# A change to a kernel

A Trainium2 kernel in Tile for eight cores. Each change is traced through the code before it is run; then its result is given, and at the end why.

## The inputs

From the reference program:

~~~python
kernel_name = 'mk_sandwich_d1_jaxref_r4_4ada02'
~~~

The reference program's inputs, by name, type and shape, before any split over the cores:

~~~text
L0_attn_x: bfloat16 [2, 2048, 256]
L0_attn_g: bfloat16 [1]
L0_attn_uv_w: bfloat16 [1152, 256]
L0_attn_gamma: bfloat16 [2, 128]
L0_attn_beta: bfloat16 [2, 128]
L0_attn_w_rel: bfloat16 [511]
L0_attn_o_w: bfloat16 [256, 512]
L0_attn_res_scale: bfloat16 [256]
L0_ffn_gate_weight: bfloat16 [32, 256]
L0_ffn_e_score_correction_bias: bfloat16 [32]
L0_ffn_experts_gate_up: bfloat16 [32, 256, 256]
L0_ffn_experts_down: bfloat16 [32, 256, 128]
L0_ffn_shared_gate_w: bfloat16 [256, 256]
L0_ffn_shared_up_w: bfloat16 [256, 256]
L0_ffn_shared_down_w: bfloat16 [256, 256]
~~~

## The kernel

This version passes the check below.

~~~python
import numpy as np
import ml_dtypes
from contextlib import ExitStack
from concourse import mybir, bass
from concourse.libnrt import PhysicalAddress, get_dma_mask_from_physical, logical_to_physical_core_id
BF = mybir.dt.bfloat16
F = mybir.dt.float32
AF = mybir.ActivationFunctionType
OP = mybir.AluOpType
AX = mybir.AxisListType
L, D, E, S, NE, I, T = 2048, 256, 512, 128, 32, 128, 512
P = 128
NEG = -1e30
CT = ((0,), (1,), (2,), (3,))
CN = (128, 128, 128, 128)
def input_shard_spec():
    return {"L0_attn_x": ("core_a", ("core_b", "hbm"), None)}
def _rope_table():
    half = S // 2
    freq = (10000.0 ** (np.arange(half) / half)).astype(np.float32)
    pos = np.arange(L, dtype=np.float32)
    ang = (pos[:, None] * freq[None]).astype(np.float32).astype(np.float64)
    c, s = np.cos(ang), np.sin(ang)
    t = np.concatenate([c, s], 1).reshape(4, 4, P, 128)
    return np.ascontiguousarray(t.transpose(0, 2, 1, 3)).reshape(4, P, 512).astype(ml_dtypes.bfloat16)
def _targets(arm):
    me = arm.logical % 4
    out = []
    for d in range(1, 4):
        dst = logical_to_physical_core_id(arm.logical - me + (me ^ d), arm.node_id_4, trn_type="TRN2")
        mask = get_dma_mask_from_physical(arm.pa.phys, dst)
        assert mask == 0xFFFF and dst // 8 == arm.pa.phys // 8
        out.append((dst, mask))
    return out
def kernel(tc, ins, outs):
    nc = tc.nc
    cs_d = nc.inline_tensor(_rope_table(), name="ropetab")
    eye = np.eye(P).astype(ml_dtypes.bfloat16)
    id_d = nc.inline_tensor(eye, name="eye")
    flag_d = nc.inline_tensor(np.repeat(np.array([[0.0], [0.0], [0.0], [1.0]] * 2, dtype=np.float32), P, 1), name="qflag")
    rev_d = nc.dram_tensor("wext", [1024], BF)
    comb_d = [nc.dram_tensor("combd%d" % i, [NE, n], BF) for i, n in enumerate(CN)]
    xb = ins["L0_attn_x"][0]
    uvw = ins["L0_attn_uv_w"]
    pid = nc.scalar.partition_id()
    quarter = nc.scalar.snap(pid % 4)
    def bcast1(ap, n):
        return ap.rearrange("(o a) -> o a", o=1).to_broadcast([P, n])
    with ExitStack() as es:
        cst = es.enter_context(tc.tile_pool(name="cst", bufs=1))
        work = es.enter_context(tc.tile_pool(name="work", bufs=2))
        work3 = es.enter_context(tc.tile_pool(name="work3", bufs=4))
        psA = es.enter_context(tc.tile_pool(name="psA", bufs=4, space=bass.MemoryType.PSUM))
        psB = es.enter_context(tc.tile_pool(name="psB", bufs=2, space=bass.MemoryType.PSUM))
        psC = es.enter_context(tc.tile_pool(name="psC", bufs=2, space=bass.MemoryType.PSUM))
        def bankA(dt=F):
            return psA.tile([P, 512 if dt == F else 1024], dt, name="bankA", tag="bankA")
        def bankB(dt=F):
            return psB.tile([P, 512 if dt == F else 1024], dt, name="bankB", tag="bankB")
        def bankC(dt=F):
            return psC.tile([P, 512 if dt == F else 1024], dt, name="bankC", tag="bankC")
        uvT = cst.tile([P, 2, 1152], BF, name="uvT")
        xo = cst.tile([P, 4, D], BF, name="xo")
        csq = cst.tile([P, 4, 128], BF, name="csq")
        ident = cst.tile([P, P], BF, name="ident")
        gb = cst.tile([P, 2, 2, S], BF, name="gb")
        gsc = cst.tile([P, 1], BF, name="gsc")
        w510 = cst.tile([P, 1], BF, name="w510")
        flg = cst.tile([P, 1], F, name="flg")
        rsc = cst.tile([P, D], BF, name="rsc")
        ebias = cst.tile([P, NE], BF, name="ebias")
        Tb = cst.tile([P, 4, 512], BF, name="Tb", tag="Tb")
        w8 = cst.tile([P, 8], BF, name="w8")
        xv = xb.rearrange("(t p) h -> p t h", p=P)
        nc.sync.dma_start(out=xo[:, 0:2, :], in_=xv[:, 0:2, :])
        nc.sync.dma_start(out=xo[:, 2:4, :], in_=xv[:, 2:4, :])
        nc.sync.dma_start_transpose(out=uvT[:, :, 512:1152], in_=uvw[512:1152, :])
        nc.sync.dma_start_transpose(out=uvT[:, :, 0:512], in_=uvw[0:512, :])
        nc.gpsimd.dma_start(out=gsc[:], in_=bcast1(ins["L0_attn_g"][:], 1))
        nc.gpsimd.dma_start(out=gb[:, 0], in_=ins["L0_attn_gamma"][:, :].rearrange("(o a) s -> o a s", o=1).to_broadcast([P, 2, S]))
        nc.gpsimd.dma_start(out=gb[:, 1], in_=ins["L0_attn_beta"][:, :].rearrange("(o a) s -> o a s", o=1).to_broadcast([P, 2, S]))
        nc.scalar.dma_start(out=ident[:], in_=id_d[:, :])
        nc.scalar.dma_start(out=w510[:], in_=bcast1(ins["L0_attn_w_rel"][510:511], 1))
        nc.scalar.dma_start(out=csq[:], in_=cs_d[bass.ds(quarter, 1), :, :].rearrange("o p (t s) -> p (o t) s", t=4))
        nc.scalar.dma_start(out=flg[:], in_=flag_d[bass.ds(pid, 1), :].rearrange("o p -> p o"))
        nc.sync.dma_start(out=rsc[:], in_=bcast1(ins["L0_attn_res_scale"][:], D))
        nc.sync.dma_start(out=ebias[:], in_=bcast1(ins["L0_ffn_e_score_correction_bias"][:], NE))
        owT = cst.tile([P, 4, D], BF, name="owT")
        gtT = cst.tile([P, 2, NE], BF, name="gtT")
        sgT = cst.tile([P, 2, 256], BF, name="sgT")
        suT = cst.tile([P, 2, 256], BF, name="suT")
        sdT = cst.tile([P, 2, 256], BF, name="sdT")
        guT = cst.tile([P, 2, 8192], BF, name="guT")
        dnT = cst.tile([P, 8192], BF, name="dnT")
        def late_loads():
            guf = ins["L0_ffn_experts_gate_up"][:, :, :].rearrange("e i h -> (e i) h")
            dnf = ins["L0_ffn_experts_down"][:, :, :].rearrange("e h i -> (e h) i")
            def gu(c):
                r = slice(c * 2048, (c + 1) * 2048)
                nc.sync.dma_start_transpose(out=guT[:, :, r], in_=guf[r, :])
            def dn(c):
                r = slice(c * 2048, (c + 1) * 2048)
                nc.sync.dma_start_transpose(out=dnT[:, r].rearrange("p (o f) -> p o f", o=1), in_=dnf[r, :])
            nc.sync.dma_start_transpose(out=owT[:], in_=ins["L0_attn_o_w"][:, :])
            nc.sync.dma_start_transpose(out=gtT[:], in_=ins["L0_ffn_gate_weight"][:, :])
            gu(0)
            nc.sync.dma_start_transpose(out=sgT[:], in_=ins["L0_ffn_shared_gate_w"][:, :])
            nc.sync.dma_start_transpose(out=suT[:], in_=ins["L0_ffn_shared_up_w"][:, :])
            gu(1)
            gu(2)
            nc.sync.dma_start_transpose(out=sdT[:], in_=ins["L0_ffn_shared_down_w"][:, :])
            gu(3)
            for c in range(4):
                dn(c)
        mhalf = cst.tile([P, 8], F, name="mhalf")
        ones = cst.tile([P, P], BF, name="ones")
        nc.vector.memset(ones[:], 1.0)
        isq = float(1.0 / np.sqrt(np.float32(S)))
        bk = cst.tile([P, 1], F, name="bk")
        wf = cst.tile([P, 1], F, name="wf")
        cnt = [0]
        def small(n):
            cnt[0] += 1
            return cst.tile([P, n], F, name="sm%d" % cnt[0])
        def stats(srcs):
            n = len(srcs)
            cnt[0] += 1
            mv = cst.tile([P, n, 2], F, name="mv%d" % cnt[0])
            st = work.tile([P, n, 6], F, name="bnst%d" % n)
            for k, s in enumerate(srcs):
                nc.vector.bn_stats(st[:, k, :], s)
            for k in range(n):
                nc.vector.bn_aggr(mv[:, k, :], st[:, k, :])
            return mv
        def rms_scale(var, n):
            a, b, r = small(n), small(n), small(n)
            nc.vector.tensor_scalar(a[:], var, scalar1=1e-5, scalar2=1e-10, op0=OP.add, op1=OP.mult)
            nc.vector.tensor_tensor(a[:], a[:], var, op=OP.max)
            nc.gpsimd.tensor_tensor(b[:], a[:], mhalf[:, 0:n], op=OP.pow)
            nc.vector.tensor_scalar(r[:], b[:], scalar1=gsc[:, 0:1], scalar2=None, op0=OP.mult)
            return r
        def ln_scale(var, n):
            a, r = small(n), small(n)
            nc.vector.tensor_scalar(a[:], var, scalar1=1e-5, scalar2=None, op0=OP.add)
            nc.gpsimd.tensor_tensor(r[:], a[:], mhalf[:, 0:n], op=OP.pow)
            return r
        def shift(mv, r, n):
            b = small(n)
            nc.vector.scalar_tensor_tensor(b[:], mv[:, :, 0], -1.0, r[:], op0=OP.mult, op1=OP.mult)
            return b
        def normed(out, src, r, b, k):
            nc.scalar.activation(out, src, AF.Identity, scale=r[:, k:k + 1], bias=b[:, k:k + 1])
        def weave(*lists):
            lists = [list(l) for l in lists]
            while any(lists):
                for l in lists:
                    if l:
                        l.pop(0)()
        def rope(m, cs_, a, n, r1):
            g_ = gb[:, 0, a:a + 1, :].to_broadcast([P, n, S])
            b_ = gb[:, 1, a:a + 1, :].to_broadcast([P, n, S])
            r2 = work.tile([P, n, S], BF, name="roper2%d" % n)
            c_ = cs_[:, :, 0:64].rearrange("p t (o s) -> p t o s", o=1).to_broadcast([P, n, 2, 64])
            s_ = cs_[:, :, 64:128].rearrange("p t (o s) -> p t o s", o=1).to_broadcast([P, n, 2, 64])
            r0 = work.tile([P, n, S], BF, name="roper0%d" % n)
            mv = r0[:].rearrange("p t (o s) -> p t o s", o=2)
            tt = nc.vector.tensor_tensor
            return [
                lambda: tt(r0[:], m[:], g_, op=OP.mult),
                lambda: tt(r0[:], r0[:], b_, op=OP.add),
                lambda: tt(r1[:].rearrange("p t (o s) -> p t o s", o=2), mv, c_, op=OP.mult),
                lambda: tt(r2[:].rearrange("p t (o s) -> p t o s", o=2), mv, s_, op=OP.mult),
                lambda: tt(r1[:, :, 0:64], r1[:, :, 0:64], r2[:, :, 64:128], op=OP.subtract),
                lambda: tt(r1[:, :, 64:128], r1[:, :, 64:128], r2[:, :, 0:64], op=OP.add),
            ]
        def flip(r1, out, n=4, act=False):
            pt = bankA(BF)
            for t in range(n):
                nc.tensor.transpose(pt[:, t * P:(t + 1) * P], r1[:, t, :], ident)
            if act:
                nc.scalar.copy(out, pt[:, 0:n * P])
            else:
                nc.vector.tensor_copy(out, pt[:, 0:n * P])
        kown = cst.tile([P, 512], BF, name="kown")
        krem = cst.tile([P, 3, 512], BF, name="krem")
        vown = cst.tile([P, 4, 512], BF, name="vown")
        vrem = cst.tile([P, 4, 4, 512], BF, name="vrem", tag="vrem")
        xc = cst.tile([P, 4, D], BF, name="xc")
        xcT = cst.tile([P, 4, 2, P], BF, name="xcT")
        xno = cst.tile([P, 4, D], BF, name="xno")
        xnoT = cst.tile([P, 2, T], BF, name="xnoT")
        qT = cst.tile([P, T], BF, name="qT")
        uT = cst.tile([P, 4, T], BF, name="uT")
        mvo = cst.tile([P, 4, 2], F, name="mvo")
        class Own:
            def __init__(self, t0, n):
                self.t0, self.n, self.sl = t0, n, slice(t0 * P, (t0 + n) * P)
            def centred(self):
                st = work.tile([P, self.n, 6], F, name="bno%d" % self.n)
                self.pt = bankA(BF)
                for t in range(self.n):
                    nc.vector.bn_stats(st[:, t, :], xo[:, t, :])
                for t in range(self.n):
                    nc.vector.bn_aggr(mvo[:, t, :], st[:, t, :])
            def shifted(self, t):
                nc.vector.tensor_scalar(xc[:, t, :], xo[:, t, :], scalar1=mvo[:, t, 0:1], scalar2=None, op0=OP.subtract)
                for h in range(2):
                    nc.tensor.transpose(self.pt[:, (2 * t + h) * P:(2 * t + h + 1) * P], xc[:, t, h * P:(h + 1) * P], ident)
            def lift(self, t, eng):
                (eng.copy if eng is nc.scalar else eng.tensor_copy)(xcT[:, t:t + 2, :, :].rearrange("p t h c -> p (t h c)"), self.pt[:, t * 256:(t + 2) * 256])
            def scale(self):
                n = self.n
                mv = mvo[:, self.t0:self.t0 + n, :]
                a, b, r = small(n), small(n), small(n)
                self.r = r
                def last():
                    nc.vector.tensor_tensor(a[:], a[:], mv[:, :, 1], op=OP.max)
                    nc.gpsimd.tensor_tensor(b[:], a[:], mhalf[:, 0:n], op=OP.pow)
                    nc.gpsimd.tensor_scalar(r[:], b[:], scalar1=gsc[:, 0:1], scalar2=None, op0=OP.mult)
                return [lambda: nc.vector.tensor_scalar(a[:], mv[:, :, 1], scalar1=1e-10, scalar2=1e-15, op0=OP.mult, op1=OP.add), last]
            def norm(self):
                def one(k):
                    t = self.t0 + k
                    nc.vector.tensor_scalar(xno[:, t, :], xo[:, t, :], scalar1=mvo[:, t, 0:1], scalar2=self.r[:, k:k + 1], op0=OP.subtract, op1=OP.mult)
                return [lambda k=k: one(k) for k in range(self.n)]
            def flipx(self):
                n = self.n
                pt = bankB(BF)
                for h in range(2):
                    for k in range(n):
                        nc.tensor.transpose(pt[:, (h * n + k) * P:(h * n + k + 1) * P], xno[:, self.t0 + k, h * P:(h + 1) * P], ident)
                nc.vector.tensor_copy(xnoT[:, :, self.sl], pt[:, 0:2 * n * P].rearrange("p (h t) -> p h t", h=2))
            def base(self):
                pq = bankA()
                n = self.n
                for k in range(n):
                    for h in range(2):
                        nc.tensor.matmul(pq[:, k * P:(k + 1) * P], xcT[:, k, h, :], uvT[:, h, 1024:1152], start=(h == 0), stop=(h == 1))
                self.b = cst.tile([P, n, S], BF, name="base")
                for k in range(n):
                    nc.scalar.activation(self.b[:, k, :], pq[:, k * P:(k + 1) * P], AF.Silu, scale=self.r[:, k:k + 1])
            def rope(self, a):
                r1 = cst.tile([P, self.n, S], BF, name="roped%d" % a)
                return r1, rope(self.b, csq, a, self.n, r1)
            def v(self, t):
                pv = bankB()
                for h in range(2):
                    nc.tensor.matmul(pv[:], xcT[:, t, h, :], uvT[:, h, 512:1024], start=(h == 0), stop=(h == 1))
                nc.scalar.activation(vown[:, t, :], pv[:], AF.Silu, scale=self.r[:, t:t + 1])
            def u(self):
                n = self.n * P
                m = 512 // n
                for e0 in range(0, 4, m):
                    pu = bankB()
                    for e in range(e0, e0 + m):
                        for h in range(2):
                            nc.tensor.matmul(pu[:, (e - e0) * n:(e - e0 + 1) * n], uvT[:, h, e * P:(e + 1) * P], xnoT[:, h, self.sl], start=(h == 0), stop=(h == 1))
                    nc.scalar.activation(uT[:, e0:e0 + m, self.sl], pu[:, 0:m * n].rearrange("p (e t) -> p e t", e=m), AF.Silu)
        xlr = cst.tile([P, 4, D], F, name="xlr")
        def residual(t0, n):
            lro = ln_scale(mvo[:, t0:t0 + n, 1], n)
            for k in range(n):
                t = t0 + k
                nc.gpsimd.tensor_scalar(xlr[:, t, :], xo[:, t, :], scalar1=mvo[:, t, 0:1], scalar2=lro[:, k:k + 1], op0=OP.subtract, op1=OP.mult)
                nc.gpsimd.tensor_tensor(xlr[:, t, :], xlr[:, t, :], rsc[:], op=OP.mult)
        class Attn:
            def __init__(self, ck):
                self.ck, self.n, self.i0 = ck, CN[ck], CT[ck][0] * P
                self.g = 512 // self.n
                self.units = (0, 1, 2, 3)
                self.av = None
                self.K = {}
            def scores(self, u):
                n, i0 = self.n, self.i0
                ps = bankC()
                b = self.units[u]
                for k in range(4):
                    o = ps[:, k * n:(k + 1) * n]
                    kk = krem[:, b - 1, k * P:(k + 1) * P] if b else kown[:, k * P:(k + 1) * P]
                    nc.tensor.matmul(o, kk, qT[:, i0:i0 + n], start=True, stop=(b != 3))
                    if b == 3:
                        hi = 511 - i0
                        lo = hi - n
                        nc.tensor.matmul(o, ident[:], Td[:, k, hi:(lo if lo >= 0 else None):-1], start=False, stop=True)
                r = work3.tile([P, 512], BF, name="rr")
                nc.scalar.activation(r[:], ps[:], AF.Relu, scale=isq, bias=bk[:, 0:1])
                K = work3.tile([P, 512], BF, name="KK")
                nc.vector.tensor_tensor(K[:], r[:], r[:], op=OP.mult)
                self.K[u] = K
            def values(self, u):
                n = self.n
                if self.av is None:
                    self.av = [bankA() for _ in range(n // P)]
                s = self.units[u]
                for k in range(4):
                    vv = vrem[:, s - 1, k, :] if s else vown[:, k, :]
                    first = u == 0 and k == 0
                    last = u == len(self.units) - 1 and k == self.g - 1
                    for e in range(4):
                        b, o = (e * n) // 512, (e * n) % 512
                        nc.tensor.matmul(self.av[b][:, o:o + n], vv[:, e * P:(e + 1) * P], self.K[u][:, k * n:(k + 1) * n],
                                         start=(first and o == 0), stop=(last and o + n == 512), skip_group_check=True)
            def finish(self):
                n, i0 = self.n, self.i0
                uo = cst.tile([P, 4, n], BF, name="uo%d" % self.ck)
                m = 512 // n
                for b in range(len(self.av)):
                    nc.vector.tensor_tensor(uo[:, m * b:m * (b + 1), :], self.av[b][:].rearrange("p (a i) -> p a i", a=m), uT[:, m * b:m * (b + 1), i0:i0 + n], op=OP.mult)
                return uo
        x1 = cst.tile([P, 4, D], F, name="x1")
        late = {}
        gms, mks = [], []
        for ck in range(len(CT)):
            gms.append(cst.tile([P, 12], F, name="gm%d" % ck))
            mks.append(cst.tile([P, NE + 2], F, name="mk%d" % ck))
        ebh = cst.tile([P, NE], F, name="ebh")
        def post(ck, uo, res):
            ts_ = CT[ck]
            t0, nt, n = ts_[0], len(ts_), CN[ck]
            po = bankB()
            for k in range(nt):
                for e in range(4):
                    nc.tensor.matmul(po[:, k * D:(k + 1) * D], uo[:, e, k * P:(k + 1) * P], owT[:, e, :], start=(e == 0), stop=(e == 3))
            y = work.tile([P, nt, D], F, name="y%d" % nt, tag="y")
            nc.vector.tensor_tensor(y[:], po[:, 0:nt * D].rearrange("p (t h) -> p t h", t=nt), xlr[:, t0:t0 + nt, :], op=OP.add)
            mv = stats([y[:, k, :] for k in range(nt)])
            ry = ln_scale(mv[:, :, 1], nt)
            yield
            z = work.tile([P, nt, D], F, name="z%d" % nt, tag="z")
            if ck:
                by = shift(mv, ry, nt)
            for k in range(nt):
                if ck:
                    normed(z[:, k, :], y[:, k, :], ry, by, k)
                else:
                    nc.vector.tensor_scalar(z[:, k, :], y[:, k, :], scalar1=mv[:, k, 0:1], scalar2=ry[:, k:k + 1], op0=OP.subtract, op1=OP.mult)
            nc.vector.tensor_tensor(x1[:, t0:t0 + nt, :], z[:], xo[:, t0:t0 + nt, :], op=OP.add)
            mv = stats([x1[:, t, :] for t in ts_])
            rz = ln_scale(mv[:, :, 1], nt)
            yield
            if ck:
                bz = shift(mv, rz, nt)
            x2 = work.tile([P, nt, D], F, name="x2%d" % nt, tag="x2")
            xh = work.tile([P, nt, D], BF, name="xh%d" % nt, tag="xh")
            xl = work.tile([P, nt, D], BF, name="xl%d" % nt, tag="xl")
            for k in range(nt):
                for o_ in (xh, x2):
                    if ck:
                        normed(o_[:, k, :], x1[:, t0 + k, :], rz, bz, k)
                    else:
                        nc.vector.tensor_scalar(o_[:, k, :], x1[:, t0 + k, :], scalar1=mv[:, k, 0:1], scalar2=rz[:, k:k + 1], op0=OP.subtract, op1=OP.mult)
            nc.vector.tensor_tensor(xl[:], x2[:], xh[:], op=OP.subtract)
            xhT = cst.tile([P, 2, n], BF, name="xhT%d" % ck)
            xlT = cst.tile([P, 2, n], BF, name="xlT%d" % ck)
            res["x"] = xhT
            yield
            pt = bankB(BF)
            for q, src in ((0, xh), (1, xl)):
                for h in range(2):
                    for k in range(nt):
                        o = (2 * q + h) * n + k * P
                        nc.tensor.transpose(pt[:, o:o + P], src[:, k, h * P:(h + 1) * P], ident)
            nc.scalar.copy(xhT[:].rearrange("p h t -> p (h t)"), pt[:, 0:2 * n])
            nc.scalar.copy(xlT[:].rearrange("p h t -> p (h t)"), pt[:, 2 * n:4 * n])
            yield
            lg = bankB()
            for k in range(nt):
                m = 0
                for src in (xhT, xlT):
                    for h in range(2):
                        nc.tensor.matmul(lg[:, k * NE:(k + 1) * NE], src[:, h, k * P:(k + 1) * P], gtT[:, h, :], start=(m == 0), stop=(m == 3))
                        m += 1
            th = work.tile([P, NE], F, name="th")
            nc.scalar.activation(th[:], lg[:, 0:NE], AF.Tanh, scale=0.5)
            sfc = work.tile([P, NE], F, name="sfc")
            nc.vector.scalar_tensor_tensor(sfc[:], th[:], 0.5, ebh[:], op0=OP.mult, op1=OP.add)
            gm, mk = gms[ck], mks[ck]
            sf4 = sfc[:].rearrange("p (g k) -> p g k", k=4)
            nc.vector.tensor_reduce(gm[:, 0:8], sf4, axis=AX.X, op=OP.max)
            g8 = work.tile([P, 8], F, name="g8")
            nc.vector.max(g8[:], gm[:, 0:8])
            nc.vector.memset(g8[:, 4:8], NEG)
            gr = work.tile([P, 12], F, name="gr")
            nc.vector.match_replace(gr[:], g8[:], gm[:], 1e30)
            nc.vector.scalar_tensor_tensor(mk[:, 0:NE].rearrange("p (g k) -> p g k", k=4),
                                           gr[:, 0:8].rearrange("p (g o) -> p g o", o=1).to_broadcast([P, 8, 4]), 1e29, sf4, op0=OP.is_ge, op1=OP.mult)
            e8 = work.tile([P, 8], F, name="e8")
            nc.vector.max(e8[:], mk[:, 0:NE])
            nc.vector.memset(e8[:, 6:8], NEG)
            er = work.tile([P, NE + 2], F, name="er")
            nc.vector.match_replace(er[:], e8[:], mk[:], 1e30)
            sco = work.tile([P, NE], F, name="sco")
            nc.vector.tensor_scalar(sco[:], th[:], scalar1=0.5, scalar2=0.5, op0=OP.mult, op1=OP.add)
            sm = work.tile([P, 1], F, name="sm")
            nc.vector.scalar_tensor_tensor(er[:, 0:NE], er[:, 0:NE], 1e29, sco[:], op0=OP.is_ge, op1=OP.mult, accum_out=sm[:])
            nc.vector.tensor_scalar(sm[:], sm[:], scalar1=1e-20, scalar2=0.4, op0=OP.add, op1=OP.mult)
            cb = work.tile([P, 1, NE], BF, name="cb")
            nc.vector.reciprocal(sm[:], sm[:])
            nc.vector.tensor_scalar(cb[:, 0, :], er[:, 0:NE], scalar1=sm[:, 0:1], scalar2=None, op0=OP.mult)
            yield
            pc = bankB(BF)
            for k in range(nt):
                nc.tensor.transpose(pc[0:NE, k * P:(k + 1) * P], cb[:, k, :], ident)
            combT = work.tile([NE, n], BF, name="combT%d" % nt, tag="combT")
            nc.vector.tensor_copy(combT[:], pc[0:NE, 0:n])
            nc.sync.dma_start(out=comb_d[ck][:, :], in_=combT[:])
            if ck < 2:
                Cb = cst.tile([P, NE, n], BF, name="Cb%d" % ck)
            else:
                if ck == 2:
                    late["Cb"] = cst.tile([P, 2, NE, n], BF, name="Cb23", tag="vrem")
                Cb = late["Cb"][:, ck - 2]
            for c in range(4):
                nc.sync.dma_start(out=Cb[:, c * 8:(c + 1) * 8, :], in_=comb_d[ck][c * 8:(c + 1) * 8, :].rearrange("(o e) t -> o e t", o=1).to_broadcast([P, 8, n]))
            res["C"] = Cb
            yield
        LAG = 15
        hpool = es.enter_context(tc.tile_pool(name="hpool", bufs=LAG + 2))
        class Moe:
            NU = (NE + 2) // 2
            def __init__(self, ck, res, on_dve):
                self.ck, self.res, self.on_dve = ck, res, on_dve
                self.acc = None
                self.h, self.pend = {}, []
            def gateup(self, u):
                x = self.res["x"]
                pg = bankA()
                for which in range(2):
                    for k in range(2):
                        m = u * 2 + k
                        o = which * 256 + k * P
                        for h in range(2):
                            if m < 2:
                                w = (sgT, suT)[which][:, h, m * P:(m + 1) * P]
                            else:
                                w = guT[:, h, (m - 2) * 256 + which * P:(m - 2) * 256 + (which + 1) * P]
                            nc.tensor.matmul(pg[:, o:o + P], w, x[:, h, :], start=(h == 0), stop=(h == 1))
                sg = work3.tile([P, 256], BF, name="sg")
                nc.scalar.activation(sg[:], pg[:, 0:256], AF.Silu)
                hT = self.h[u] = hpool.tile([P, 256], BF, name="hT")
                nc.vector.tensor_tensor(hT[:], pg[:, 256:512], sg[:], op=OP.mult)
                if u:
                    self.pend.append(u)
            def weigh(self):
                if "C" not in self.res:
                    return
                for u in self.pend:
                    eng = nc.vector if u in self.on_dve else nc.gpsimd
                    eng.tensor_tensor(self.h[u][:], self.h[u][:], self.res["C"][:, 2 * u - 2:2 * u, :].rearrange("p e t -> p (e t)"), op=OP.mult)
                self.pend = []
            def down(self, u):
                assert u not in self.pend
                if self.acc is None:
                    self.acc = bankC()
                for k in range(2):
                    m = u * 2 + k
                    dw = sdT[:, m, :] if m < 2 else dnT[:, (m - 2) * 256:(m - 1) * 256]
                    nc.tensor.matmul(self.acc[:, 0:D], self.h[u][:, k * P:(k + 1) * P], dw, start=(m == 0), stop=(m == NE + 1))
        outf = outs[0][:, :, :].rearrange("b l h -> (b l) h")
        GT = ((0, 1), (2,), (3,))
        yos = [cst.tile([P, len(t), D], BF, name="yo%d" % i) for i, t in enumerate(GT)]
        def tail(ck, acc):
            ts_ = CT[ck]
            t0, nt = ts_[0], len(ts_)
            a3 = acc[:, 0:nt * D].rearrange("p (t h) -> p t h", t=nt)
            mv = stats([a3[:, k, :] for k in range(nt)])
            rf = ln_scale(mv[:, :, 1], nt)
            yield
            z = work.tile([P, nt, D], F, name="z%d" % nt, tag="z")
            for k in range(nt):
                nc.vector.tensor_scalar(z[:, k, :], a3[:, k, :], scalar1=mv[:, k, 0:1], scalar2=rf[:, k:k + 1], op0=OP.subtract, op1=OP.mult)
            yo = yos[max(ck - 1, 0)][:, ck % 2 if ck < 2 else 0, :].rearrange("p (t h) -> p t h", t=1)
            nc.vector.tensor_tensor(yo, z[:], x1[:, t0:t0 + nt, :], op=OP.add)
            yield
        def gather(g):
            yo, nt, t0 = yos[g], len(GT[g]), GT[g][0]
            every = cst.tile([P, 8, nt * D], BF, name="every%d" % g, tag=("every0", "Tb", "Td")[g])
            with tc.collective(replica_groups=[list(range(8))], shared_outs=[every[:]], sems=1) as cc:
                (recv,) = cc.sems
                inc = cc.remote_dma_broadcast_einops(every[:], yo[:].rearrange("p t h -> p (t h)"), remote_sem=recv, repeat="R p f -> S p R f")
                cc.wait_inc(recv, inc, acquire=[every[:]])
            for t in range(nt):
                nc.sync.dma_start(out=outf.rearrange("(r q) h -> q r h", r=8)[(t0 + t) * P:(t0 + t + 1) * P, :, :], in_=every[:, :, t * D:(t + 1) * D])
        ET = mybir.EngineType
        A = [Attn(i) for i in range(4)]
        Td = cst.tile([P, 4, 512], BF, name="Td", tag="Td")
        FRONT = {ET.PE, ET.Activation, ET.DVE, ET.Pool}
        oo = Own(0, 4)
        with tc.manual_schedule(engines=FRONT | {ET.SP}):
            table = cst.tile([P, 1], BF, name="table")
            nc.scalar.activation(table[:], ones[:, 0:1], AF.Silu)
            G, V = nc.gpsimd, nc.vector
            G.memset(mhalf[:], -0.5)
            G.tensor_copy(w8[:], w510[:, 0:1].to_broadcast([P, 8]))
            G.tensor_scalar(bk[:], w510[:], scalar1=isq, scalar2=None, op0=OP.mult)
            G.tensor_copy(wf[:], w510[:])
            nc.sync.dma_start(out=rev_d[:].rearrange("(p a) -> p a", a=8), in_=w8[:])
            nc.sync.dma_start(out=rev_d[0:511], in_=ins["L0_attn_w_rel"][:])
            nc.sync.dma_start(out=Tb[:], in_=bass.AP(tensor=rev_d, offset=0, ap=[[1, P], [128, 4], [1, 512]]))
            oo.centred()
            oo.shifted(0)
            oo.shifted(1)
            weave(oo.scale())
            oo.lift(0, nc.scalar)
            oo.shifted(2)
            oo.shifted(3)
            oo.lift(2, nc.vector)
            oo.base()
            for t in range(4):
                oo.v(t)
            kr, ops = oo.rope(1)
            weave(ops)
            flip(kr, kown[:, :], act=True)
            qr, ops = oo.rope(0)
            weave(ops)
            flip(qr, qT[:, :])
            past = cst.tile([1, 1], BF, name="past")
            G.tensor_copy(past[:], uvT[0:1, 0, 0:1])
            G.tensor_copy(past[:], uvT[0:1, 0, 512:513])
            group = tc.collective(replica_groups=[list(range(8))], shared_outs=[krem[:], vrem[:]], sems=4)
            with group as cc:
                got, passed = cc.sems[0:3], cc.sems[3]
                n_passed = cc.remote_sem_update_broadcast(passed).ins.remote_sem_inc()
                parts = [(vown[:, 0:2, :], lambda d: vrem[:, d, 0:2, :]), (kown[:, :], lambda d: krem[:, d, :]), (vown[:, 2:4, :], lambda d: vrem[:, d, 2:4, :])]
                for arm in tc.SwitchCoreId([ET.Pool], n=512):
                    to = _targets(arm)
                    for src, dst in parts:
                        for d in (1, 2, 0):
                            core, mask = to[d]
                            pa = PhysicalAddress.from_phys(core)
                            cc.remote_dma(dst(d), src, remote_sem=got[d], pid=pa.pnc, routing_id=pa.rid, dma_engine_mask=mask)
                for d in range(3):
                    cc.wait_inc(got[d], 16 * len(parts), acquire=[krem[:, d, :], vrem[:, d, :, :]])
                cc.wait_inc(passed, n_passed, acquire=[krem[:]])
            late_loads()
            weave(oo.norm())
            residual(0, 2)
            for t_ in gms + mks:
                G.memset(t_[:], NEG)
            G.tensor_scalar(ebh[:], ebias[:], scalar1=0.5, scalar2=None, op0=OP.add)
            V.tensor_scalar(Td[:], Tb[:], scalar1=wf[:, 0:1], scalar2=flg[:, 0:1], op0=OP.subtract, op1=OP.mult)
            SQ = [(a, 0) for a in A] + [(a, 1) for a in A] + [(a, u) for a in A for u in (2, 3)]
            SQ[0][0].scores(0)
            SQ[1][0].scores(0)
            for k in range(4):
                SQ[k + 2][0].scores(SQ[k + 2][1])
                SQ[k][0].values(SQ[k][1])
            oo.flipx()
            residual(2, 2)
            oo.u()
        def adv(g, n=1):
            for _ in range(n):
                next(g, None)
        with tc.manual_schedule(engines={ET.PE, ET.Pool}):
            R = [{} for _ in CT]
            G = [None] * 4
            steps = {11: [0], 12: [0], 13: [0, 1], 14: [1], 15: [0, 1, 2]}
            for k in range(4, len(SQ)):
                a, u = SQ[k]
                if k + 2 < len(SQ):
                    SQ[k + 2][0].scores(SQ[k + 2][1])
                for p_ in steps.get(k, ()):
                    adv(G[p_])
                a.values(u)
                if u == 3:
                    G[a.ck] = post(a.ck, a.finish(), R[a.ck])
            on_dve = (range(1, 17, 3), (4, 9, 14), (4, 9, 14, 15, 16), (0, 1, 2, 3, 5, 7, 9, 11, 12, 13, 14, 15, 16))
            moes = [Moe(ck, R[ck], on_dve[ck]) for ck in range(4)]
            NU = Moe.NU
            steps = {0: [0], 1: [3, 1], 2: [2, 3], 3: [1], 4: [2], 6: [0], 8: [2, 3], 10: [1, 2], 14: [3], 16: [3], 18: [2], 24: [3]}
            tails, gathers = {}, {48: 0, 64: 1}
            d = 0
            for g in range(4 * NU + LAG):
                if g < 4 * NU:
                    moes[g // NU].gateup(g % NU)
                for p_ in steps.get(g, ()):
                    adv(G[p_])
                for m in moes:
                    m.weigh()
                if g in tails:
                    adv(tails[g])
                if g in gathers:
                    gather(gathers[g])
                while d < 4 * NU and d + max(6, LAG - d // 3) <= g:
                    moes[d // NU].down(d % NU)
                    d += 1
                    if d % NU == 0 and d < 4 * NU:
                        t = tail(d // NU - 1, moes[d // NU - 1].acc)
                        tails[g + 1] = tails[g + 5] = t
            t3 = tail(3, moes[3].acc)
            adv(t3, 3)
            gather(2)
~~~

## The check

Each version is built for the chip and then run in the instruction-level simulator with its race detector on. The run must end, and the outputs must be finite and agree with the reference within bounds. A version can fail by a data race, a semaphore race, a deadlock, NaN or inf, wrong values, a read of memory that it has not written, or a refusal by the build. The simulator fills memory that was never written with NaN and refuses most reads of bytes that still belong to an earlier tile. Tile gives a tile its slot at its first write; tiles of one tag take their slots in the order in which the code first writes them, while other ready work may be reordered; a deadlock over slots is found when the kernel is built.

## Change 1, to the kernel above

~~~diff
--- before.py
+++ after.py
@@ -197,7 +197,7 @@
                 self.t0, self.n, self.sl = t0, n, slice(t0 * P, (t0 + n) * P)
             def centred(self):
                 st = work.tile([P, self.n, 6], F, name="bno%d" % self.n)
-                self.pt = bankA(BF)
+                self.pt = [bankA(BF), bankA(BF)]
                 for t in range(self.n):
                     nc.vector.bn_stats(st[:, t, :], xo[:, t, :])
                 for t in range(self.n):
@@ -205,9 +205,9 @@
             def shifted(self, t):
                 nc.vector.tensor_scalar(xc[:, t, :], xo[:, t, :], scalar1=mvo[:, t, 0:1], scalar2=None, op0=OP.subtract)
                 for h in range(2):
-                    nc.tensor.transpose(self.pt[:, (2 * t + h) * P:(2 * t + h + 1) * P], xc[:, t, h * P:(h + 1) * P], ident)
+                    nc.tensor.transpose(self.pt[t // 2][:, (2 * (t % 2) + h) * P:(2 * (t % 2) + h + 1) * P], xc[:, t, h * P:(h + 1) * P], ident)
             def lift(self, t, eng):
-                (eng.copy if eng is nc.scalar else eng.tensor_copy)(xcT[:, t:t + 2, :, :].rearrange("p t h c -> p (t h c)"), self.pt[:, t * 256:(t + 2) * 256])
+                (eng.copy if eng is nc.scalar else eng.tensor_copy)(xcT[:, t:t + 2, :, :].rearrange("p t h c -> p (t h c)"), self.pt[t // 2][:, 0:512])
             def scale(self):
                 n = self.n
                 mv = mvo[:, self.t0:self.t0 + n, :]
@@ -496,7 +496,9 @@
             G.tensor_copy(wf[:], w510[:])
             nc.sync.dma_start(out=rev_d[:].rearrange("(p a) -> p a", a=8), in_=w8[:])
             nc.sync.dma_start(out=rev_d[0:511], in_=ins["L0_attn_w_rel"][:])
-            nc.sync.dma_start(out=Tb[:], in_=bass.AP(tensor=rev_d, offset=0, ap=[[1, P], [128, 4], [1, 512]]))
+            warm = bankC()
+            for _ in range(40):
+                nc.tensor.matmul(warm[:, 0:P], ones[:], ones[:], start=True, stop=True)
             oo.centred()
             oo.shifted(0)
             oo.shifted(1)
@@ -517,28 +519,37 @@
             past = cst.tile([1, 1], BF, name="past")
             G.tensor_copy(past[:], uvT[0:1, 0, 0:1])
             G.tensor_copy(past[:], uvT[0:1, 0, 512:513])
-            group = tc.collective(replica_groups=[list(range(8))], shared_outs=[krem[:], vrem[:]], sems=4)
+            group = tc.collective(replica_groups=[list(range(8))], shared_outs=[krem[:], vrem[:]], sems=5)
             with group as cc:
-                got, passed = cc.sems[0:3], cc.sems[3]
+                got, passed, sent = cc.sems[0:3], cc.sems[3], cc.sems[4]
                 n_passed = cc.remote_sem_update_broadcast(passed).ins.remote_sem_inc()
-                parts = [(vown[:, 0:2, :], lambda d: vrem[:, d, 0:2, :]), (kown[:, :], lambda d: krem[:, d, :]), (vown[:, 2:4, :], lambda d: vrem[:, d, 2:4, :])]
                 for arm in tc.SwitchCoreId([ET.Pool], n=512):
                     to = _targets(arm)
-                    for src, dst in parts:
-                        for d in (1, 2, 0):
-                            core, mask = to[d]
-                            pa = PhysicalAddress.from_phys(core)
-                            cc.remote_dma(dst(d), src, remote_sem=got[d], pid=pa.pnc, routing_id=pa.rid, dma_engine_mask=mask)
-                for d in range(3):
-                    cc.wait_inc(got[d], 16 * len(parts), acquire=[krem[:, d, :], vrem[:, d, :, :]])
+                    n_sent = [0]
+                    def send(d, dst, src, slot=None):
+                        core, mask = to[d]
+                        pa = PhysicalAddress.from_phys(core)
+                        cc.remote_dma(dst, src, remote_sem=got[d if slot is None else slot], local_sem=sent, pid=pa.pnc, routing_id=pa.rid, dma_engine_mask=mask)
+                        n_sent[0] += 16
+                    send(1, vrem[:, 1, 0:2, :], vown[:, 0:2, :])
+                    send(1, vrem[:, 1, 2:4, :], vown[:, 2:4, :])
+                    send(1, krem[:, 1, :], kown[:, :])
+                    send(0, vrem[:, 0, :, :], vown[:])
+                    send(0, krem[:, 0, :], kown[:, :])
+                    cc.wait_inc(got[1], 48, acquire=[krem[:, 1, :], vrem[:, 1, :, :]], block_collective=True)
+                    send(0, vrem[:, 2, :, :], vrem[:, 1, :, :], 2)
+                    send(0, krem[:, 2, :], krem[:, 1, :], 2)
+                for d in (0, 2):
+                    cc.wait_inc(got[d], 32, acquire=[krem[:, d, :], vrem[:, d, :, :]])
+                cc.wait_inc(sent, n_sent[0], acquire_for_writing=[vown[:], kown[:], vrem[:], krem[:]])
                 cc.wait_inc(passed, n_passed, acquire=[krem[:]])
+            G.dma_start(out=Tb[:], in_=bass.AP(tensor=rev_d, offset=0, ap=[[1, P], [128, 4], [1, 512]]))
             late_loads()
             weave(oo.norm())
             residual(0, 2)
             for t_ in gms + mks:
                 G.memset(t_[:], NEG)
             G.tensor_scalar(ebh[:], ebias[:], scalar1=0.5, scalar2=None, op0=OP.add)
-            V.tensor_scalar(Td[:], Tb[:], scalar1=wf[:, 0:1], scalar2=flg[:, 0:1], op0=OP.subtract, op1=OP.mult)
             SQ = [(a, 0) for a in A] + [(a, 1) for a in A] + [(a, u) for a in A for u in (2, 3)]
             SQ[0][0].scores(0)
             SQ[1][0].scores(0)
@@ -562,6 +573,8 @@
                 for p_ in steps.get(k, ()):
                     adv(G[p_])
                 a.values(u)
+                if k == 7:
+                    nc.vector.tensor_scalar(Td[:], Tb[:], scalar1=wf[:, 0:1], scalar2=flg[:, 0:1], op0=OP.subtract, op1=OP.mult)
                 if u == 3:
                     G[a.ck] = post(a.ck, a.finish(), R[a.ck])
             on_dve = (range(1, 17, 3), (4, 9, 14), (4, 9, 14, 15, 16), (0, 1, 2, 3, 5, 7, 9, 11, 12, 13, 14, 15, 16))
~~~

### Trace

1. The hunks, in order.
- `self.pt` becomes a list of two `bankA(BF)` tiles (tag bankA, 4 slots).
- `shifted` and `lift` index `self.pt[t // 2]`.
- The SP load of `Tb` goes. `warm = bankC()` and 40 matmuls on `ones` come in.
- The collective takes 5 semaphores. Its nine direct sends become five direct sends and two forwards, with `local_sem=sent`, a wait inside the arm, and a wait on `sent`.
- `Tb` is now loaded by `G.dma_start` after the group.
- The write of `Td` leaves the first schedule block and goes under `if k == 7` in the second, after `a.values(u)`.

2. Does the split of `pt` keep columns and banks right? For t=0, the transposes use `pt[0]` columns (0+h)*128, that is 0:128 and 128:256. For t=1 they use 256:384 and 384:512. For t=2 they use `pt[1]` 0:256, and for t=3 `pt[1]` 256:512. `lift(0)` reads `pt[0][:, 0:512]` and `lift(2)` reads `pt[1][:, 0:512]`. The destination `xcT[:, t:t+2]` has 2*2*128 = 512 elements, so the shapes agree. Each tile is 1024 bf16, which is 2 KiB or one bank. Two of four bankA slots are taken, in code order, before `base` takes a third, and both are read by the lifts. ScalarE's lift of half 0 and TensorE's transposes of half 1 now lie in different banks. Nothing is wrong here.

3. Is `warm` legal? `ones` is memset by VectorE before the block. The output is 128 fp32 columns of one bank, each matmul has `start=True`, and both operands are bf16 [128,128] in SBUF. Nobody reads `warm`, so its slot is released after its last matmul. bankC has two slots: `warm` takes one, and `scores` takes the next ones, written later on the same TensorE queue. PSUM remains at 4+2+2 = 8 banks. This closes.

4. Does the new routing put the right data in each slot? `to[d]` is the core at me^(d+1).
- `send(1, ...)` goes to me^2, into its `vrem[:, 1]` and `krem[:, 1]`. Three transfers at 16 each give got[1] = 48, which matches `wait_inc(got[1], 48`.
- `send(0, ...)` goes to me^1 and fills slot 0. Two transfers give got[0] = 32.
- The forwards send slot 1, the data of me^2, to me^1 with slot 2. Seen from the receiver r = me^1, the data belongs to r^1^2 = r^3, which is what slot 2 held in the passing code through `to[2]`. got[2] = 32.

`for d in (0, 2)` waits for 32 on both. Each slot has exactly one sending core, so no early count from another core can fill it.

5. Do the forwards read data that has landed? They follow `wait_inc(got[1], 48, acquire=[krem[:, 1, :], vrem[:, 1, :, :]], ...)` in the arm on the Pool queue. The DMA page of the Trainium skill says only the full increment means all data has landed; 48 is all three transfers, so a partial mix cannot meet it. Can the wait cycle? A core makes both sends to me^2 and those to me^1 before it waits, and the awaited sends of me^2 are likewise before that core's own wait. There is no cycle. How `block_collective=True` is handled is not printed.

6. Is `n_sent` right? The list is reset in each arm, and each arm makes 3+2+2 = 7 sends, so 112 after the last arm. The final `wait_inc(sent, n_sent[0], ...)` waits for 112, which every core reaches. That wait covers the sources `vown`, `kown`, and slot 1 of `vrem` and `krem`, before `Cb23` may take the tag vrem.

7. Is the moved `Tb` load sound? `rev_d` is written by two SP DMAs that stay in place, and the read of `rev_d` follows them in the code, so Tile tracks it. The highest element is 127 + 3*128 + 511 = 1022, below 1024. `Tb` has one writer, and the tag's second tile, `every1`, is written much later in `gather(1)`. The source rows overlap, which the DMA page allows for a source. The load does no cast.

8. Who writes `Td` before its first read? The read is in `scores` under `if b == 3`: `Td[:, k, hi:(lo if lo >= 0 else None):-1]`, with `b = self.units[u]` and units (0, 1, 2, 3). So only u=3 reads it. The order is
`SQ = [(a, 0) for a in A] + [(a, 1) for a in A] + [(a, u) for a in A for u in (2, 3)]`.
Indices 0–3 are u=0, 4–7 are u=1, 8 is (A0,2), 9 is (A0,3), 10 is (A1,2), 11 is (A1,3), and so on to 15, which is (A3,3).

9. The loop in the first block, k = 0..3, scores SQ[2]..SQ[5], with u = 0 or 1. No read of `Td`.
The second loop starts at k=4. Each trip first runs `SQ[k + 2][0].scores(SQ[k + 2][1])`, then the posts, then `a.values(u)`, then the new line.
- k=4 scores SQ[6], u=1.
- k=5 scores SQ[7], u=1.
- k=6 scores SQ[8] = (A0,2), with no read of `Td`.
- k=7 scores SQ[9] = (A0,3). Here b=3, i0=0, hi=511, lo=383, and four matmuls read `Td[:, k, 511:383:-1]`. Then `values` runs for SQ[7], and only afterwards comes `nc.vector.tensor_scalar(Td[:], Tb[:], ...)`.

10. Could another write or reordering save the read? `Td` is made by `cst.tile(..., tag="Td")`, and the removed line was its only earlier write. The other tile of the tag, `every2`, is written in the last gather. VectorE is not in the second manual schedule, `{ET.PE, ET.Pool}`, so it may be reordered. However, dependencies follow trace order: the four matmuls come first, so the later `Td` write is a write-after-read against them and may not pass ahead. The tile also gets its slot at its first write, so at these reads it holds no data of its own. The read of unwritten memory stands on every schedule.

11. What would the values do? If the read were let through, the NaN fill would enter `ps`, then `r` and `K` for A0. The read itself is met before that. Operands of the moved instruction are fine: `wf` and `flg` are [P,1] fp32 in SBUF, and `nc.vector` is used, so the rebinding of `G` to a list does not matter.

12. Weighing. The PSUM split, the warm-up, the relay counts and the `Tb` load all close on the printed lines. The certain fault is `Td`: first read at k=7 by `scores(3)` of A0, and first written later in the same trip. The forecast is a read of memory that was never written. A build that stops because the tile has no slot yet would be the same fault in another form, and NaN is its less likely face.

Verdict before the run: it reads memory that it has not written, or goes out of bounds (chance of passing: 4 in 100).

### Result

The version read memory that it had not written, or went out of bounds.

~~~text
concourse.bass_interp.WorkerFailure: Worker process crashed during simulation: 1 (exit code 1), 2 (exit code 1), 3 (exit code 1), 4 (exit code 1), 5 (exit code 1), 6 (exit code 1), 7 (exit code 1), 8 (exit code 1)
Worker 1 raised RuntimeError: Attempt to read data for sbuf tensor Td_179 (id: 54) accessed memory that's uninitialized
(The other workers' errors are in this exception's `raised`, and on stderr.)
~~~

## Trying a fix

Step 9 found this fault. The message's `Td_179` is the tile that `scores` reads at k=7 for SQ[9], one line group ahead of the write under `if k == 7`. Worker 1's uninitialized read is that one. The write must end trip 6, after which come all readers.

~~~diff
--- before.py
+++ after.py
@@ -574,5 +574,5 @@
                     adv(G[p_])
                 a.values(u)
-                if k == 7:
+                if k == 6:
                     nc.vector.tensor_scalar(Td[:], Tb[:], scalar1=wf[:, 0:1], scalar2=flg[:, 0:1], op0=OP.subtract, op1=OP.mult)
                 if u == 3:
~~~

Trip 6 scores SQ[8], which has u=2 and reads no `Td`; the write then precedes the reads of SQ[9], SQ[11], SQ[13] and SQ[15], so those matmuls wait for it. No tile, slot or count changes. The write waits only for `Tb`, `wf` and `flg`. The remaining risk is a fault in the relay, its 112 `sent` counts or the Pool load of `Tb` that the crash hid. Chance of passing: 85 in 100.

The patched version passed the check.

The pass confirms the order of write and first read, and with it the 112 count and the Pool load of `Tb` as far as the simulator checks them; the patched version was not run on a chip. The patch cures the fault and gives up one trip of the write's delay. "The write must end trip 6" is too strong: the end of trip 4 or 5, or trip 7 ahead of its `scores` call, also precedes every reader. The relay, the warm-up and the split `pt` were not tested alone.

## Why change 1 failed

Tile takes dependencies in the order of the code: a write that follows reads is ordered after them (write after read), so no reordering of VectorE can put it first. Before the change, the write of `Td` stood before `SQ[0][0].scores(0)`, ahead of every reader.

A chip would be harmed too: the printed order gives A0's fourth score unit stale bytes instead of the values of `Td` (`Tb` less `wf` where `flg` is 1, zeros where it is 0), on every core (not run).

The trace in hindsight. Steps 8, 9 and 10 decided it, and they hold. Step 5 miscounts: a core makes three sends to me^2 before its wait, not "both", as step 4 counts; the argument that the wait cannot cycle is unchanged. Step 12's open alternative, a build that stops for want of a slot, is settled: the version built and the simulator raised the error. The relay doubt in step 5 closes, since `block_collective=True` makes a real Pool wait that holds the forwards; the patched version keeps those lines, as well as the split `pt`, the warm-up and the later `Tb` load.

To carry over. When a tile's only write is moved into a loop that issues its reader some trips ahead, find the first trip whose look-ahead call reads the tile, and check that the write stands before that call in code order.
